# A change to a kernel

A Trainium2 kernel in raw Bass. Each change is traced through the code before it is run; then its result is given, and at the end why.

## The inputs

From the reference program:

~~~python
kernel_name = 'mk_gnn_preln_d2_gnn_r64_ad88f1'
~~~

The reference program's inputs, by name, type and shape:

~~~text
x: float32 [100000, 128]
src: int32 [125000]
dst: int32 [125000]
L0_gnn_W1: float32 [256, 128]
L0_gnn_b1: float32 [128]
L0_gnn_W2: float32 [128, 128]
L0_gnn_b2: float32 [128]
L1_gnn_W_in: float32 [128, 128]
L1_gnn_b_in: float32 [128]
L1_gnn_W_out: float32 [128, 128]
L1_gnn_b_out: float32 [128]
L1_gnn_w_ih: float32 [384, 256]
L1_gnn_w_hh: float32 [384, 128]
L1_gnn_b_ih: float32 [384]
L1_gnn_b_hh: float32 [384]
~~~

## The kernel

This version passes the check below. Parts that the changes do not touch are left out, as marked.

~~~python
from contextlib import ExitStack
import concourse.bass as bass
from concourse import mybir
P = 128
D = 128
TILES = 3
GROUP = TILES * P
UN = 8
PEEL = 3
U = 8
BIG = 3.0e38
EPS = 1e-5
F32 = mybir.dt.float32
F16 = mybir.dt.float16
BF16 = mybir.dt.bfloat16
I32 = mybir.dt.int32
# ... lines 17 to 23 left out
    rounds = -(-n_edges // P)
# ... lines 25 to 35 left out
    def slot(self, depth, back=0):
        return (self.c - back) % depth
    def count(self, per=1, back=0):
        return (self.i * UN + (self.c - back + 1)) * per
    def landed(self, turns, back=0, per=16):
        return (self.i * (UN // turns) + ((self.c - back) // turns + 1)) * per
def loop(eng, turns, stages):
    for n in range(PEEL * UN):
        for lag, stage in stages:
            if n >= lag:
                stage(Step(0, n - lag))
    with eng.Fori(0, turns) as i:
        for n in range(PEEL * UN, (PEEL + 1) * UN):
            for lag, stage in stages:
                stage(Step(i, n - lag))
    for n in range(max(lag for lag, _ in stages)):
        for lag, stage in stages:
            if n < lag:
                stage(Step(turns, PEEL * UN + n - lag))
def build(nc, n_nodes, n_edges, x, src, dst, weights, out):
    G, COLS, ROUNDS, TC = sizes(n_nodes, n_edges)
    CHUNKS = ROUNDS * G
    TMAX = P * TC
    PAD_KEY = 2 * n_nodes
    NO_LIST = float(1 << 20)
    lists = [nc.dram_tensor(f"lists_{by}", ((CHUNKS + 1) * P, 4), F16, kind="Internal").ap() for by in ("dst", "src")]
# ... lines 62 to 66 left out
    with ctx:
        def sb(name, shape, dt):
            return ctx.enter_context(nc.sbuf_tensor(name, shape, dt))
        def ps(name, shape, dt=F32):
            return ctx.enter_context(nc.psum_tensor(name, shape, dt))
        def sem(name):
            return ctx.enter_context(nc.semaphore(name))
        ones_f = sb("ones_f", [P, P], F32)
        ones_b = sb("ones_b", [P, P], BF16)
        ident_f = sb("ident_f", [P, P], F32)
        before = sb("before", [P, P], BF16)
# ... lines 78 to 82 left out
        looped = sb("looped", [P, 1], F32)
        rounds_i = sb("rounds_i", [P, 1], I32)
        n_turns = sb("n_turns", [P, 1], I32)
        with ExitStack() as prep:
            def tb(name, shape, dt):
                return prep.enter_context(nc.sbuf_tensor(name, shape, dt))
# ... lines 89 to 108 left out
            B = tb("B", [P, 4, G], BF16)
# ... lines 110 to 126 left out
            rank_ps = [prep.enter_context(nc.psum_tensor(f"rank_ps{k}", [P, 512], F32)) for k in range(2)]
# ... lines 128 to 233 left out
                        pe.wait_ge(sems["onehot"], i * N + n + 1)
                        nc.tensor.matmul(rank_ps[n % 2][:, 0:G], before[:, :], B[:, n % 4, :],
                                         start=False, stop=False, skip_group_check=True).then_inc(sems["rank"], 1)
# ... lines 237 to 255 left out
            def _(v):
                done = [0]
                def link(ins):
                    done[0] += 1
                    ins.then_inc(s_v, 1)
                    v.wait_ge(s_v, done[0])
# ... lines 262 to 319 left out
                def rank(sems, chain):
                    N = 2 * U * 2
                    PER = 9
                    def onehot(n, i):
# ... lines 324 to 326 left out
                        V.tensor_scalar(B[:, n % 4, :], iota_g[:, :], kb8[:, h, k, u:u + 1], None, ALU.is_equal).then_inc(sems["onehot"], 1)
                    def read(n, i):
                        h, u, k = n // (2 * U), n // 2 % U, n % 2
                        v.wait_ge(sems["rank"], i * N + n + 1)
# ... lines 331 to 372 left out
                rank(rank_sems[0], s_chain[0])
# ... lines 374 to 378 left out
                with v.If(rmax > 1):
# ... lines 380 to 382 left out
                    rank(rank_sems[1], s_chain[1])
# ... lines 384 to 395 left out
                link(V.tensor_scalar(tt[:, 2, :], tt[:, 6, :], -1.0, float(CHUNKS), ALU.mult, ALU.add))
                link(V.tensor_tensor(tt[:, 2, :], tt[:, 2, :], tt[:, 7, :], ALU.mult))
                link(V.tensor_tensor(tt[:, 6, :], tt[:, 6, :], tt[:, 2, :], ALU.add))
                link(V.tensor_copy(ti[:, 0, :], tt[:, 4, :]))
                link(V.tensor_copy(rounds_i[:, :], red[:, 4:5]))
                link(V.tensor_copy(ti[:, 1, :], tt[:, 6, :]))
                link(V.tensor_scalar(kept_i[:, 4:5], ends[:, G - 1:G], float(UN), None, ALU.add))
                link(V.tensor_scalar(kept_i[:, 5:6], kept_i[:, 4:5], 3, None, ALU.arith_shift_right))
                link(V.tensor_scalar(n_turns[:, 0:1], kept_i[:, 5:6], -float(PEEL), None, ALU.add))
                V.memset(ti[:, 2, :], 0).then_inc(s_tab, 1)
        layer_max(nc, locals())
        layer_gru(nc, locals())
def layer_max(nc, env):
    G, TMAX, n_nodes, weights, lists = (env[k] for k in ("G", "TMAX", "n_nodes", "weights", "lists"))
    x, x1_dram, h1_dram, step_dram, stepf_dram = (env[k] for k in ("x", "x1_dram", "h1_dram", "step_dram", "stepf_dram"))
    ones_f, ones_b, ident_f, n_turns, looped, rounds_i = (env[k] for k in ("ones_f", "ones_b", "ident_f", "n_turns", "looped", "rounds_i"))
    NPAD = (G + 1) * GROUP
    max_turns = TMAX // UN - PEEL
    with ExitStack() as ctx:
        def sb(name, shape, dt=F32):
            return ctx.enter_context(nc.sbuf_tensor(name, shape, dt))
        def ps(name, shape, dt=F32):
            return ctx.enter_context(nc.psum_tensor(name, shape, dt))
        def sem(name):
            return env["ctx"].enter_context(nc.semaphore(name))
        w1a = sb("w1a", [P, D])
        w1b = sb("w1b", [P, D])
# ... lines 423 to 442 stand in the diff
        place = sb("place", [P, 2, P + 2], F16)
        dplace = sb("dplace", [P, 2, P + 1], F16)
        sorted4 = sb("sorted4", [P, 2, 4])
# ... lines 446 to 452 stand in the diff
        mv = sb("mv", [P, 2, 5, 2])
        std = sb("std", [P, 2, 5])
# ... lines 455 to 472 stand in the diff
        mv1 = sb("mv1", [P, 2, 3, 2])
        std1 = sb("std1", [P, 2, 3])
        rs1 = sb("rs1", [P, 2, 3])
        nm1 = sb("nm1", [P, 2, 3])
        h1s = sb("h1s", [P, 4, GROUP])
        ps_k = ps("ps_k", [P, 512])
        ps_t = ps("ps_t", [P, 512])
# ... lines 480 to 490 stand in the diff
        block = ctx.enter_context(nc.Block())
        def turns_of(eng):
            return eng.value_load(n_turns[0:1, 0:1], min_val=1, max_val=max_turns)
        def after(eng, name, st, per=1, back=0):
            if st.past(back):
                eng.wait_ge(S[name], st.count(per, back))
        def landed(eng, sems, st, back=0, per=16):
            if st.past(back):
                eng.wait_ge(sems[st.slot(len(sems), back)], st.landed(len(sems), back, per))
        @block.sync
        def _(sp):
            for tile, src in ((w1a, weights["W1"][0:D, :]), (w1b, weights["W1"][D:2 * D, :]), (w2, weights["W2"]),
                              (b1, weights["b1"].rearrange("(p o) -> p o", o=1)), (b2, weights["b2"].rearrange("(p o) -> p o", o=1))):
                sp.dma_start(tile[:, :], src).then_inc(S["weights"], 16)
            sp.dma_start(step_row[:, :, :], step_dram[0:2, :].rearrange("(o k) t -> o k t", o=1)).then_inc(S["weights"], 16)
            sp.dma_start(step_f[:, :, :], stepf_dram.rearrange("(o k) t -> o k t", o=1).broadcast_to([P, 3, TMAX])).then_inc(S["weights"], 16)
            sp.wait_ge(S["weights"], 7 * 16)
# ... lines 508 to 515 stand in the diff
                sp.dma_start(x3[:, st.slot(UN), :, :],
                             x[bass.ds(base, GROUP), :].rearrange("(p t) d -> p t d", t=TILES)).then_inc(d_x[st.slot(4)], 16)
            def rows_out(st):
                base = sp.value_load(step_row[0:1, 0, bass.ds(st.t, 1)], min_val=0, max_val=NPAD - GROUP)
                for name, sems, tile, dram in (("x1", d_x1, x1s, x1_dram), ("h1", d_h1, h1s, h1_dram)):
                    after(sp, name, st, per=1 if name == "x1" else 3)
# ... lines 522 to 528 stand in the diff
        @block.gpsimd
# ... lines 530 to 543 stand in the diff
                             pattern=[[-1, P]], channel_multiplier=1).then_inc(S["const"], 1)
            turns = turns_of(pool)
            def gather(st):
                after(pool, "idx", st, per=3)
                after(pool, "h", st, per=5, back=4)
                pool.sem_inc(S["go"], 1)
                for q in range(2):
# ... lines 551 to 572 stand in the diff
                A.activation(std[:, st.slot(2), :], mv[:, st.slot(2), :, 1], ACT.Sqrt, bias=eps[:, :]).then_inc(S["std"], 1)
# ... lines 574 to 580 stand in the diff
                                 scale=rs[:, st.slot(4), q:q + 1]).then_inc(S["h"], 1)
# ... lines 582 to 610 stand in the diff
                A.activation(std1[:, st.slot(2), :], mv1[:, st.slot(2), :, 1], ACT.Sqrt, bias=eps[:, :]).then_inc(S["std1"], 1)
            def normalize1(st):
                after(act, "rs1", st, per=2)
                landed(act, d_h1, st, back=4)
# ... lines 615 to 628 stand in the diff
                after(pe, "srt", st, per=2, back=2)
                T.matmul(ps_k[:, 0:P], rep[:, st.slot(2), :], ident_h[:, :], start=True, stop=False)
                T.matmul(ps_k[:, 0:P], ident_h[:, :], half_before[:, :], start=False, stop=True).then_inc(S["key"], 1)
            def sort(st):
# ... lines 633 to 688 stand in the diff
            done = [0]
            def link(ins):
                done[0] += 1
# ... lines 692 to 729 stand in the diff
                                       op0=ALU.mult, op1=ALU.add).then_inc(S["idx"], 1)
                V.tensor_scalar(idx[:, st.slot(4), 1:2], sorted4[:, s2, 2:3], step_f[:, 0, bass.ds(st.t, 1)], float(NPAD - 1),
                                ALU.add, ALU.min).then_inc(S["idx"], 1)
                after(v, "oh", st, back=UN)
                V.scalar_tensor_tensor(out=last_loc[:, st.slot(UN), :], in0=sorted4[:, s2, 3:4], scalar=0.0, in1=sorted4[:, s2, 2:3],
                                       op0=ALU.not_equal, op1=ALU.mult).then_inc(S["idx"], 1)
            def statistics(st):
                s2 = st.slot(2)
                landed(v, d_x, st)
                landed(v, d_gat, st, per=32)
                after(v, "mv", st, per=5, back=2)
# ... lines 741 to 788 stand in the diff
                landed(v, d_x1, st, back=4)
                after(v, "h1", st, per=3, back=4)
                v.sem_inc(S["go"], 1)
                with v.If(has_loops > 0):
                    V.tensor_tensor(x1s[:, st.slot(4), :], x_rows, ps_o[:, 0:GROUP], ALU.add).then_inc(S["x1"], 1)
                with v.Else():
                    after(v, "x1", st, back=1)
                    V.tensor_scalar(raw[:, 0, :], ps_o[:, 0:GROUP], -BIG / 2, None, ALU.is_gt).then_inc(S["raw"], 1)
                    v.wait_ge(S["raw"], st.count(2) - 1)
# ... lines 798 to 807 stand in the diff
                for q in range(3):
                    V.bn_aggr(mv1[:, st.slot(2), q, :], stats1[:, st.slot(2), q, :]).then_inc(S["mv1"], 1)
            def scales1(st):
# ... lines 811 to 821 stand in the diff
    ones_b, ident_f, n_turns, looped, rounds_i = (env[k] for k in ("ones_b", "ident_f", "n_turns", "looped", "rounds_i"))
    NPAD = (G + 1) * GROUP
    H3 = 3 * D
    max_turns = TMAX // UN - PEEL
    with ExitStack() as ctx:
        def sb(name, shape, dt=F32):
            return ctx.enter_context(nc.sbuf_tensor("g_" + name, shape, dt))
        def ps(name):
            return ctx.enter_context(nc.psum_tensor("gp_" + name, [P, 512], F32))
        w_in = sb("w_in", [P, D])
        w_out = sb("w_out", [P, D])
        w_ih = sb("w_ih", [P, 3, 2 * D])
        w_hh = sb("w_hh", [P, 3, D])
        w_ihT = sb("w_ihT", [P, 2, H3])
        lhs = sb("lhs", [P, 3, H3])
        b_side = sb("b_side", [P, 2])
        b_ih = sb("b_ih", [P, 3])
        b_hh = sb("b_hh", [P, 3])
        b_gate = sb("b_gate", [P, 4])
        c_gate = sb("c_gate", [P, 2, 3])
        c_sum = sb("c_sum", [P, 3])
        c_pick = sb("c_pick", [P, 2, TILES, 2 * TILES])
        c_rows = sb("c_rows", [2 * TILES, TILES, H3])
        step_row = sb("step_row", [1, 2, TMAX], I32)
        step_f = sb("step_f", [P, 3, TMAX])
        own_part = sb("own_part", [P, TMAX])
        looped_i = sb("looped_i", [P, 1], I32)
        iota_loc = sb("iota_loc", [P, TILES, P])
        ent = sb("ent", [P, UN, 2, 4], F16)
        idx = sb("idx", [P, 4, 2], I32)
        rows = sb("rows", [P, 4, 2, D])
        part = sb("part", [P, 4, 2, 2, D], F16)
        onehot = sb("onehot", [P, 2, 2, GROUP], F16)
        ones_h = sb("ones_h", [P, 1], F16)
        h_rows = sb("h_rows", [P, 4, TILES * D])
        x_rows = sb("x_rows", [P, 4, TILES * D])
        hT = sb("hT", [P, UN, GROUP])
# ... lines 859 to 875 left out
        ps_s0, ps_s1, ps_r, ps_z, ps_nh, ps_ni, ps_t, ps_o = (ps(q) for q in ("s0", "s1", "r", "z", "nh", "ni", "t", "o"))
# ... lines 877 to 879 left out
        S = {q: env["ctx"].enter_context(nc.semaphore(f"g_{q}")) for q in names}
        d_ent, d_gat, d_h, d_x, d_out = ([env["ctx"].enter_context(nc.semaphore(f"g_{q}{k}")) for k in range(depth)]
# ... lines 882 to 884 left out
        def turns_of(eng):
            return eng.value_load(n_turns[0:1, 0:1], min_val=1, max_val=max_turns)
        def after(eng, name, st, per=1, back=0):
            if st.past(back):
                eng.wait_ge(S[name], st.count(per, back))
        def landed(eng, sems, st, back=0, per=16):
# ... lines 891 to 893 left out
        def _(sp):
            def load(tile, src):
                sp.dma_start(tile, src).then_inc(S["weights"], 16)
            load(w_in[:, :], weights["W_in"])
            load(w_out[:, :], weights["W_out"])
            load(w_ih[:, :, :], weights["w_ih"].rearrange("(g p) j -> p g j", p=P))
            load(w_hh[:, :, :], weights["w_hh"].rearrange("(g p) j -> p g j", p=P))
            load(b_side[:, 0:1], weights["b_in"].rearrange("(p o) -> p o", o=1))
            load(b_side[:, 1:2], weights["b_out"].rearrange("(p o) -> p o", o=1))
            for tile, name in ((b_ih, "b_ih"), (b_hh, "b_hh")):
                for g in range(3):
                    load(tile[:, g:g + 1], weights[name][g * D:(g + 1) * D].rearrange("(p o) -> p o", o=1))
            load(step_row[:, :, :], step_dram[0:2, :].rearrange("(o k) t -> o k t", o=1))
            load(step_f[:, :, :], stepf_dram.rearrange("(o k) t -> o k t", o=1).broadcast_to([P, 3, TMAX]))
            sp.wait_ge(S["weights"], N_LOADS * 16)
            turns = turns_of(sp)
            def base_of(st):
                return sp.value_load(step_row[0:1, 0, bass.ds(st.t, 1)], min_val=0, max_val=NPAD - GROUP)
            def group_rows(dram, base):
# ... lines 913 to 918 stand in the diff
                    sp.dma_start(ent[:, st.slot(UN), k, :], lists[k][bass.ds(chunk * P, P), :]).then_inc(d_ent[st.slot(4)], 16)
            def h_in(st):
                base = base_of(st)
                after(sp, "tn", st, back=4)
                sp.sem_inc(S["go"], 1)
                after(sp, "sum", st, per=2, back=4)
                sp.dma_start(h_rows[:, st.slot(4), :], group_rows(h1_dram, base)).then_inc(d_h[st.slot(4)], 16)
            def x_in(st):
                base = base_of(st)
                after(sp, "out", st, back=4)
                sp.dma_start(x_rows[:, st.slot(4), :], group_rows(x1_dram, base)).then_inc(d_x[st.slot(4)], 16)
            def rows_out(st):
                base = base_of(st)
                after(sp, "out", st)
                landed(sp, d_out, st, back=1)
                sp.dma_start(group_rows(out, base), out_rows[:, st.slot(4), :]).then_inc(d_out[st.slot(2)], 16)
            loop(sp, turns, [(0, entries_in), (5, h_in), (11, x_in), (15, rows_out)])
            landed(sp, d_out, Step(turns, PEEL * UN - 1))
            sp.sem_inc(S["go"], 1)
        @block.gpsimd
        def _(pool):
            G_ = nc.gpsimd
            G_.iota(iota_loc[:, :, :], pattern=[[1, TILES], [TILES, P]], base=1, channel_multiplier=0,
                    allow_small_or_imprecise_dtypes=True).then_inc(S["const"], 1)
            G_.memset(ones_h[:, :], 1.0).then_inc(S["const"], 1)
            pool.wait_ge(S["prep"], 12 + 2 * TILES)
            turns = turns_of(pool)
            def gather(st):
# ... lines 947 to 949 left out
                pool.sem_inc(S["go"], 1)
# ... lines 951 to 954 left out
            def low_part(st):
                after(pool, "high", st)
                after(pool, "agg", st, back=4)
                G_.tensor_tensor(part[:, st.slot(4), 1, :, :], rows[:, st.slot(4), :, :], part[:, st.slot(4), 0, :, :],
                                 ALU.subtract).then_inc(S["low"], 1)
            def blend(st):
                s2 = st.slot(2)
                after(pool, "n", st)
                after(pool, "e", st, back=2)
                G_.tensor_tensor(d[:, s2, :], hT[:, st.slot(UN), :], n[:, st.slot(4), :], ALU.subtract).then_inc(S["d"], 1)
# ... lines 965 to 967 left out
                G_.tensor_tensor(e[:, s2, :], z[:, st.slot(4), :], d[:, s2, :], ALU.mult).then_inc(S["e"], 1)
            loop(pool, turns, [(12, blend), (6, low_part), (3, gather)])
        @block.scalar
        def _(act):
            A = nc.scalar
            act.wait_ge(S["prep"], 12 + 2 * TILES)
            turns = turns_of(act)
            def high_part(st):
                landed(act, d_gat, st, per=32)
                after(act, "agg", st, back=4)
                A.copy(part[:, st.slot(4), 0, :, :], rows[:, st.slot(4), :, :]).then_inc(S["high"], 1)
# ... lines 979 to 998 left out
            def columns(st):
# ... lines 1000 to 1004 left out
        def _(pe):
            T = nc.tensor
            pe.wait_ge(S["weights"], N_LOADS * 16)
            for g in range(3):
                for side in range(2):
                    T.transpose((ps_r, ps_z)[side][:, g * D:(g + 1) * D], w_ih[:, g, side * D:(side + 1) * D], ident_f[:, :])
                mm = T.transpose(ps_nh[:, g * D:(g + 1) * D], w_hh[:, g, :], ident_f[:, :])
# ... lines 1012 to 1019 left out
            for side in range(2):
                for g in range(3):
                    mm = T.matmul(ps_o[:, side * 3 + g:side * 3 + g + 1], w_ihT[:, side, g * D:(g + 1) * D], b_side[:, side:side + 1],
# ... lines 1023 to 1025 left out
            turns = turns_of(pe)
            has_loops = pe.value_load(looped_i[0:1, 0:1], min_val=0, max_val=1)
            def turn_h(st):
                landed(pe, d_h, st)
                after(pe, "mT1", st, back=1)
                for q in range(TILES):
                    mm = T.transpose(ps_t[:, q * P:(q + 1) * P], h_rows[:, st.slot(4), q * D:(q + 1) * D], ident_f[:, :])
                mm.then_inc(S["tn"], 1)
            def turn_mean(k):
                def stage(st):
# ... lines 1036 to 1040 left out
                    for q in range(TILES + k):
                        mm = T.transpose(ps_t[:, q * P:(q + 1) * P], mean[:, st.slot(2), (k * TILES + q) * D:(k * TILES + q + 1) * D], ident_f[:, :])
                    mm.then_inc(S[f"tm{k}"], 1)
                return stage
            def aggregate(st):
# ... lines 1046 to 1049 left out
                for k in range(2):
                    for t in range(TILES):
                        chosen = onehot[:, st.slot(2), k, t * P:(t + 1) * P]
                        for q in range(2):
                            T.matmul(ps_s[k][:, t * D:(t + 1) * D], chosen, part[:, st.slot(4), q, k, :], start=(q == 0), stop=(q == 1),
                                     skip_group_check=True)
                        mm = T.matmul(ps_s[k][:, GROUP + t:GROUP + t + 1], chosen, ones_h[:, :], start=True, stop=True, skip_group_check=True)
                mm.then_inc(S["agg"], 1)
            def gates(st):
                s2 = st.slot(2)
# ... lines 1060 to 1065 left out
                def gate(bank, g, sides, name, corrected):
                    for q, side in enumerate(sides):
                        last = q == len(sides) - 1 and not corrected
                        mm = T.matmul(bank[:, 0:GROUP], lhs[:, side, g * D:(g + 1) * D], moving[side], start=(q == 0), stop=last)
                    if corrected:
                        for t in range(TILES):
                            mm = T.matmul(bank[:, t * P:(t + 1) * P], c_rows[:, t, g * D:(g + 1) * D], mT1[0:2 * TILES, s2, GROUP:GROUP + P],
                                          start=False, stop=True, skip_group_check=True)
                    mm.then_inc(S[name], 1)
                pe.sem_inc(S["go"], 1)
# ... lines 1076 to 1096 left out
            def link(ins):
                done[0] += 1
                ins.then_inc(S["prep"], 1)
                v.wait_ge(S["prep"], done[0])
# ... lines 1101 to 1150 left out
                v.sem_inc(S["go"], 1)
# ... lines 1152 to 1236 left out
~~~

## The check

Each version is built for the chip and then run in the instruction-level simulator with its race detector on. The run must end, and the outputs must be finite and agree with the reference within bounds. A version can fail by a data race, a semaphore race, a deadlock, NaN or inf, wrong values, a read of memory that it has not written, or a refusal by the build. The simulator fills memory that was never written with NaN and refuses most reads of bytes that still belong to an earlier tile.

## Change 1, to the kernel above

~~~diff
--- before.py
+++ after.py
@@ -423,20 +423,23 @@
         w2 = sb("w2", [P, D])
         b1 = sb("b1", [P, 1])
         b2 = sb("b2", [P, 1])
-        b2_self = sb("b2_self", [P, 1])
+        w1d = sb("w1d", [P, D])
+        b1_own = sb("b1_own", [P, 1])
+        no_own = sb("no_own", [P, 1])
+        gap = sb("gap", [P, 1])
         eps = sb("eps", [P, 1])
-        minus_big = sb("minus_big", [P, 1])
-        tmp1 = sb("tmp1", [P, 2])
+        rounds_f = sb("rounds_f", [P, 1])
+        general_f = sb("general_f", [P, 1])
         looped_i = sb("looped_i", [P, 1], I32)
+        general_i = sb("general_i", [P, 1], I32)
         step_row = sb("step_row", [1, 2, TMAX], I32)
         step_f = sb("step_f", [P, 3, TMAX])
         ones_h = sb("ones_h", [P, P], F16)
         ident_h = sb("ident_h", [P, P], F16)
         half_before = sb("half_before", [P, P], F16)
         iota_n = sb("iota_n", [P, P + 2])
-        iota_loc = sb("iota_loc", [P, TILES, P], BF16)
-        iota_locf = sb("iota_locf", [P, TILES, P])
-        ent = sb("ent", [P, 4, 4], F16)
+        iota_loc = sb("iota_loc", [P, TILES, P])
+        ent = sb("ent", [P, UN, 4], F16)
         rep = sb("rep", [P, 2, P], F16)
         junk = sb("junk", [P, 2, P])
         rank = sb("rank", [P, 2])
@@ -446,7 +449,7 @@
         reset = sb("reset", [P, UN, P])
         idx = sb("idx", [P, 4, 2], I32)
         last_loc = sb("last_loc", [P, UN, 1])
-        carry = sb("carry", [P, UN, 1])
+        carry = sb("carry", [P, 1])
         x3 = sb("x3", [P, UN, TILES, D])
         xg = sb("xg", [P, 4, 2, D])
         stats = sb("stats", [P, 2, 5, 6])
@@ -455,18 +458,18 @@
         rs = sb("rs", [P, 4, 5])
         nm = sb("nm", [P, 4, 5])
         h = sb("h", [P, 2, 5, D])
-        diff = sb("diff", [P, 2, D])
-        hT = sb("hT", [P, 2, GROUP])
-        eT = sb("eT", [P, 2, 2 * P])
-        hid = sb("hid", [P, 2, 512])
-        own = sb("own", [P, 4, GROUP])
+        hT = sb("hT", [P, 2, 5 * P])
+        hid = sb("hid", [P, 4, 5 * P])
         runmax = sb("runmax", [P, 2, P])
+        reached = sb("reached", [P, 2, P])
+        gain = sb("gain", [P, 2, P])
         part = sb("part", [P, 2, 3, D], BF16)
         rest = sb("rest", [P, 2, D])
         onehot = sb("onehot", [P, 2, GROUP], BF16)
-        absent = sb("absent", [P, 2, GROUP])
-        found = sb("found", [P, 2, GROUP])
         resT = sb("resT", [P, 2, GROUP])
+        absent = sb("absent", [P, GROUP])
+        found = sb("found", [P, GROUP])
+        kept = sb("kept_max", [P, 2, GROUP])
         raw = sb("raw", [P, 2, GROUP])
         x1s = sb("x1s", [P, 4, GROUP])
         stats1 = sb("stats1", [P, 2, 3, 6])
@@ -480,11 +483,11 @@
         ps_e = ps("ps_e", [P, 512])
         ps_h = ps("ps_h", [P, 512])
         ps_m = ps("ps_m", [P, 512])
+        ps_g = ps("ps_g", [P, 512])
         ps_x = ps("ps_x", [P, 512])
-        ps_p = ps("ps_p", [P, 512])
         ps_o = ps("ps_o", [P, 512])
-        names = ("weights const prep rep key rank pe dp sorted srt idx bn mv std rs h diff tn te hT hidep hide msge "
-                 "scan scT hi r1 mid lo oh self t3 ext t1 t2 cont O x1 bn1 mv1 std1 rs1 h1 raw carry go").split()
+        names = ("weights const prep rep key rank pe dp sorted srt idx bn mv std rs h tn te hT hidep hide msge "
+                 "scan most gain scT hi r1 mid lo oh seen t1 t2 cont ext res O x1 bn1 mv1 std1 rs1 h1 raw carry go").split()
         S = {n: sem(f"a_{n}") for n in names}
         d_ent, d_x, d_gat = ([sem(f"a_{n}{q}") for q in range(4)] for n in ("ent_in", "x_in", "gathered"))
         d_x1, d_h1 = ([sem(f"a_{n}{q}") for q in range(2)] for n in ("x1_out", "h1_out"))
@@ -508,8 +511,10 @@
             turns = turns_of(sp)
             def entries_in(st):
                 chunk = sp.value_load(step_row[0:1, 1, bass.ds(st.t, 1)], min_val=0, max_val=env["CHUNKS"])
-                after(sp, "sorted", st, back=4)
-                sp.dma_start(ent[:, st.slot(4), :], lists[0][bass.ds(chunk * P, P), :]).then_inc(d_ent[st.slot(4)], 16)
+                after(sp, "rep", st, back=4)
+                sp.sem_inc(S["go"], 1)
+                after(sp, "sorted", st, back=UN)
+                sp.dma_start(ent[:, st.slot(UN), :], lists[0][bass.ds(chunk * P, P), :]).then_inc(d_ent[st.slot(4)], 16)
             def x_in(st):
                 base = sp.value_load(step_row[0:1, 0, bass.ds(st.t, 1)], min_val=0, max_val=NPAD - GROUP)
                 after(sp, "x1", st, back=UN)
@@ -522,7 +527,7 @@
                     landed(sp, sems, st, back=1)
                     sp.dma_start(dram[bass.ds(base, GROUP), :].rearrange("(p t) d -> p (t d)", t=TILES),
                                  tile[:, st.slot(4), :]).then_inc(sems[st.slot(2)], 16)
-            loop(sp, turns, [(0, entries_in), (4, x_in), (12, rows_out)])
+            loop(sp, turns, [(0, entries_in), (6, x_in), (15, rows_out)])
             for sems in (d_x1, d_h1):
                 landed(sp, sems, Step(turns, PEEL * UN - 1))
                 sp.sem_inc(S["carry"], 1)
@@ -530,14 +535,13 @@
         def _(pool):
             G_ = nc.gpsimd
             G_.iota(iota_n[:, :], pattern=[[1, P + 2]], base=-1, channel_multiplier=0, allow_small_or_imprecise_dtypes=True).then_inc(S["const"], 1)
-            G_.iota(iota_locf[:, :, :], pattern=[[1, TILES], [TILES, P]], base=1, channel_multiplier=0,
+            G_.iota(iota_loc[:, :, :], pattern=[[1, TILES], [TILES, P]], base=1, channel_multiplier=0,
                     allow_small_or_imprecise_dtypes=True).then_inc(S["const"], 1)
             G_.memset(ones_h[:, :], 1.0).then_inc(S["const"], 1)
             G_.memset(eps[:, :], EPS).then_inc(S["const"], 1)
-            G_.memset(minus_big[:, :], -BIG).then_inc(S["const"], 1)
             G_.memset(half_before[:, :], -0.5).then_inc(S["const"], 1)
-            G_.memset(resT[:, :, :], 0.0).then_inc(S["const"], 1)
-            pool.wait_ge(S["const"], 7)
+            G_.memset(kept[:, :, :], 0.0).then_inc(S["const"], 1)
+            pool.wait_ge(S["const"], 6)
             G_.affine_select(out=half_before[:, :], in_=half_before[:, :], compare_op=ALU.is_gt, fill=0.0, base=0,
                              pattern=[[-1, P]], channel_multiplier=1).then_inc(S["const"], 1)
             G_.affine_select(out=ident_h[:, :], in_=ones_h[:, :], compare_op=ALU.is_equal, fill=0.0, base=0,
@@ -551,22 +555,19 @@
                     G_.indirect_dma_start(out=xg[:, st.slot(4), q, :], out_offset=None, in_=x[:, :],
                                           in_offset=bass.IndirectOffsetOnAxis(ap=idx[:, st.slot(4), q:q + 1], axis=0)
                                           ).then_inc(d_gat[st.slot(4)], 16)
-            def difference(st):
-                after(pool, "h", st, per=5)
-                after(pool, "te", st, back=2)
-                G_.tensor_tensor(diff[:, st.slot(2), :], h[:, st.slot(2), 3, :], h[:, st.slot(2), 4, :], ALU.subtract).then_inc(S["diff"], 1)
             def low_part(st):
                 after(pool, "mid", st)
                 after(pool, "ext", st, back=2)
                 G_.tensor_tensor(part[:, st.slot(2), 2, :], rest[:, st.slot(2), :], part[:, st.slot(2), 1, :], ALU.subtract).then_inc(S["lo"], 1)
-            loop(pool, turns, [(6, difference), (3, gather), (8, low_part)])
+            loop(pool, turns, [(6, gather), (11, low_part)])
         @block.scalar
         def _(act):
             A = nc.scalar
             turns = turns_of(act)
             act.wait_ge(S["weights"], 7 * 16)
-            act.wait_ge(S["const"], 9)
-            act.wait_ge(S["prep"], 2)
+            act.wait_ge(S["const"], 8)
+            act.wait_ge(S["prep"], 9)
+            general = act.value_load(general_i[0:1, 0:1], min_val=0, max_val=1)
             def deviation(st):
                 after(act, "mv", st, per=5)
                 after(act, "rs", st, per=2, back=2)
@@ -574,7 +575,6 @@
             def normalize(st):
                 after(act, "rs", st, per=2)
                 after(act, "te", st, back=2)
-                after(act, "diff", st, back=2)
                 for q in range(5):
                     rows = x3[:, st.slot(UN), q, :] if q < 3 else xg[:, st.slot(4), q - 3, :]
                     A.activation(h[:, st.slot(2), q, :], rows, ACT.Relu, bias=nm[:, st.slot(4), q:q + 1],
@@ -582,29 +582,30 @@
             def columns(st):
                 after(act, "tn", st)
                 after(act, "hidep", st, back=2)
-                A.copy(hT[:, st.slot(2), :], ps_t[:, 0:GROUP]).then_inc(S["hT"], 1)
+                A.copy(hT[:, st.slot(2), 0:4 * P], ps_t[:, :]).then_inc(S["hT"], 1)
                 after(act, "te", st)
-                after(act, "scT", st, back=2)
-                A.copy(eT[:, st.slot(2), :], ps_e[:, 0:2 * P]).then_inc(S["hT"], 1)
-            def hidden_e(st):
+                A.copy(hT[:, st.slot(2), 4 * P:5 * P], ps_e[:, 0:P]).then_inc(S["hT"], 1)
+            def hidden(st):
                 after(act, "hidep", st)
-                after(act, "msge", st, back=2)
-                A.activation(hid[:, st.slot(2), :], ps_h[:, :], ACT.Relu, bias=b1[:, :]).then_inc(S["hide"], 1)
-            def self_message(st):
-                after(act, "scan", st)
-                after(act, "t3", st, back=4)
-                A.activation(own[:, st.slot(4), :], ps_m[:, 0:GROUP], ACT.Identity, bias=b2_self[:, :]).then_inc(S["self"], 1)
+                after(act, "ext", st, back=4)
+                A.activation(hid[:, st.slot(4), 0:4 * P], ps_h[:, :], ACT.Relu, bias=b1_own[:, :], scale=looped[:, :]).then_inc(S["hide"], 1)
+                A.activation(hid[:, st.slot(4), 4 * P:5 * P], ps_e[:, P:2 * P], ACT.Relu, bias=b1[:, :]).then_inc(S["hide"], 1)
             def high_part(st):
                 after(act, "scT", st)
                 after(act, "ext", st, back=2)
-                A.copy(part[:, st.slot(2), 0, :], ps_e[:, 256:384]).then_inc(S["hi"], 1)
+                A.copy(part[:, st.slot(2), 0, :], ps_g[:, 0:P]).then_inc(S["hi"], 1)
             def middle_part(st):
                 after(act, "r1", st)
                 A.copy(part[:, st.slot(2), 1, :], rest[:, st.slot(2), :]).then_inc(S["mid"], 1)
-            def absence(st):
+            def results(st):
                 after(act, "ext", st)
-                after(act, "t2", st, back=2)
-                A.activation(absent[:, st.slot(2), :], ps_p[:, 0:GROUP], ACT.Identity, bias=minus_big[:, :], scale=BIG).then_inc(S["t1"], 1)
+                after(act, "O", st, back=2)
+                A.activation(resT[:, st.slot(2), :], ps_x[:, 0:GROUP], ACT.Identity, bias=b2[:, :]).then_inc(S["res"], 1)
+                act.sem_inc(S["go"], 1)
+                with act.If(general > 0):
+                    after(act, "seen", st)
+                    after(act, "t2", st, back=1)
+                    A.activation(absent[:, :], ps_o[:, 0:GROUP], ACT.Identity, bias=no_own[:, :], scale=gap[:, :]).then_inc(S["t1"], 1)
             def deviation1(st):
                 after(act, "mv1", st, per=3)
                 after(act, "rs1", st, per=2, back=2)
@@ -615,14 +616,16 @@
                 for q in range(3):
                     A.activation(h1s[:, st.slot(4), q * D:(q + 1) * D], x1s[:, st.slot(4), q * D:(q + 1) * D], ACT.Relu,
                                  bias=nm1[:, st.slot(2), q:q + 1], scale=rs1[:, st.slot(2), q:q + 1]).then_inc(S["h1"], 1)
-            loop(act, turns, [(12, normalize1), (8, self_message), (9, absence), (7, hidden_e), (6, normalize), (6, columns), (8, high_part),
-                              (8, middle_part), (11, deviation1), (5, deviation)])
+            loop(act, turns, [(11, high_part), (8, deviation), (14, deviation1), (9, columns), (12, results), (8, normalize), (11, middle_part),
+                              (14, normalize1), (9, hidden)])
         @block.tensor
         def _(pe):
             T = nc.tensor
             turns = turns_of(pe)
             pe.wait_ge(S["weights"], 7 * 16)
-            pe.wait_ge(S["const"], 9)
+            pe.wait_ge(S["const"], 8)
+            pe.wait_ge(S["prep"], 9)
+            general = pe.value_load(general_i[0:1, 0:1], min_val=0, max_val=1)
             def keys(st):
                 after(pe, "rep", st)
                 after(pe, "rank", st, back=1)
@@ -633,56 +636,58 @@
                 after(pe, "dp", st)
                 landed(pe, d_ent, st)
                 after(pe, "srt", st, per=2, back=1)
-                s2, e4 = st.slot(2), ent[:, st.slot(4), :]
+                s2, e4 = st.slot(2), ent[:, st.slot(UN), :]
                 T.matmul(ps_k[:, 256:259], place[:, s2, 1:P + 1], e4[:, 0:3], start=True, stop=True)
                 T.matmul(ps_k[:, 259:260], dplace[:, s2, 1:P + 1], e4[:, 2:3], start=True, stop=True)
                 T.matmul(ps_k[:, P:2 * P], rep[:, s2, :], dplace[:, s2, 0:P], start=True, stop=True).then_inc(S["sorted"], 1)
             def turn_rows(st):
                 after(pe, "h", st, per=5)
                 after(pe, "hT", st, per=2, back=1)
-                for q in range(3):
-                    mm = T.transpose(ps_t[:, q * P:(q + 1) * P], h[:, st.slot(2), q, :], ident_f[:, :])
+                for q in range(4):
+                    mm = T.transpose(ps_t[:, q * P:(q + 1) * P], h[:, st.slot(2), (0, 1, 2, 4)[q], :], ident_f[:, :])
                 mm.then_inc(S["tn"], 1)
-            def turn_edges(st):
-                after(pe, "diff", st)
-                after(pe, "hT", st, per=2, back=1)
-                after(pe, "hi", st, back=3)
-                after(pe, "r1", st, back=3)
-                T.transpose(ps_e[:, 0:P], h[:, st.slot(2), 4, :], ident_f[:, :])
-                T.transpose(ps_e[:, P:2 * P], diff[:, st.slot(2), :], ident_f[:, :]).then_inc(S["te"], 1)
+                after(pe, "hide", st, per=2, back=1)
+                T.transpose(ps_e[:, 0:P], h[:, st.slot(2), 3, :], ident_f[:, :]).then_inc(S["te"], 1)
             def mlp(st):
                 after(pe, "hT", st, per=2)
-                after(pe, "hide", st, back=1)
+                after(pe, "hide", st, per=2, back=1)
                 s2 = st.slot(2)
-                T.matmul(ps_h[:, 0:GROUP], w1a[:, :], hT[:, s2, 0:GROUP], start=True, stop=True, skip_group_check=True)
-                T.matmul(ps_h[:, GROUP:512], w1a[:, :], eT[:, s2, 0:P], start=True, stop=False, skip_group_check=True)
-                T.matmul(ps_h[:, GROUP:512], w1b[:, :], eT[:, s2, P:2 * P], start=False, stop=True, skip_group_check=True).then_inc(S["hidep"], 1)
-            def mlp2(st):
-                after(pe, "hide", st)
-                after(pe, "scan", st, back=1)
-                after(pe, "self", st, back=1)
-                T.matmul(ps_m[:, :], w2[:, :], hid[:, st.slot(2), :], start=True, stop=True).then_inc(S["msge"], 1)
-            def turn_messages(st):
-                after(pe, "scan", st)
+                T.matmul(ps_h[:, :], w1a[:, :], hT[:, s2, 0:4 * P], start=True, stop=True)
+                T.matmul(ps_e[:, P:2 * P], w1d[:, :], hT[:, s2, 3 * P:4 * P], start=True, stop=False)
+                T.matmul(ps_e[:, P:2 * P], w1b[:, :], hT[:, s2, 4 * P:5 * P], start=False, stop=True).then_inc(S["hidep"], 1)
+            def messages(st):
+                after(pe, "hide", st, per=2)
+                after(pe, "gain", st, back=1)
+                T.matmul(ps_m[:, 0:2 * P], w2[:, :], hid[:, st.slot(4), 3 * P:5 * P], start=True, stop=True).then_inc(S["msge"], 1)
+            def turn_gains(st):
+                after(pe, "gain", st)
                 after(pe, "hi", st, back=1)
                 after(pe, "r1", st, back=1)
-                T.transpose(ps_e[:, 256:384], runmax[:, st.slot(2), :], ident_f[:, :]).then_inc(S["scT"], 1)
+                T.transpose(ps_g[:, 0:P], gain[:, st.slot(2), :], ident_f[:, :]).then_inc(S["scT"], 1)
             def spread(st):
                 after(pe, "lo", st)
                 after(pe, "oh", st)
-                after(pe, "t2", st, back=1)
+                after(pe, "res", st, back=1)
+                T.matmul(ps_x[:, 0:GROUP], w2[:, :], hid[:, st.slot(4), 0:GROUP], start=True, stop=False)
                 for q in range(3):
-                    T.matmul(ps_x[:, 0:GROUP], part[:, st.slot(2), q, :], onehot[:, st.slot(2), :], start=(q == 0), stop=(q == 2))
-                T.matmul(ps_p[:, 0:GROUP], ones_b[:, :], onehot[:, st.slot(2), :], start=True, stop=True).then_inc(S["ext"], 1)
+                    mm = T.matmul(ps_x[:, 0:GROUP], part[:, st.slot(2), q, :], onehot[:, st.slot(2), :], start=False, stop=(q == 2))
+                mm.then_inc(S["ext"], 1)
             def turn_results(st):
-                after(pe, "t3", st)
-                after(pe, "cont", st)
                 after(pe, "x1", st, back=1)
-                for q in range(3):
-                    mm = T.transpose(ps_o[:, q * P:(q + 1) * P], resT[:, st.slot(2), q * P:(q + 1) * P], ident_f[:, :])
-                mm.then_inc(S["O"], 1)
-            loop(pe, turns, [(9, spread), (10, turn_results), (7, mlp), (6, turn_rows), (1, keys), (2, sort), (6, turn_edges),
-                             (8, turn_messages), (7, mlp2)])
+                pe.sem_inc(S["go"], 1)
+                with pe.If(general > 0):
+                    T.matmul(ps_o[:, 0:GROUP], ones_b[:, :], onehot[:, st.slot(2), :], start=True, stop=True).then_inc(S["seen"], 1)
+                    after(pe, "t1", st)
+                    after(pe, "cont", st)
+                    for q in range(3):
+                        mm = T.transpose(ps_o[:, q * P:(q + 1) * P], kept[:, st.slot(2), q * P:(q + 1) * P], ident_f[:, :])
+                    mm.then_inc(S["O"], 1)
+                with pe.Else():
+                    after(pe, "res", st)
+                    for q in range(3):
+                        mm = T.transpose(ps_o[:, q * P:(q + 1) * P], resT[:, st.slot(2), q * P:(q + 1) * P], ident_f[:, :])
+                    mm.then_inc(S["O"], 1)
+            loop(pe, turns, [(9, turn_rows), (10, messages), (12, spread), (4, sort), (9, mlp), (10, turn_gains), (12, turn_results), (3, keys)])
         @block.vector
         def _(v):
             V = nc.vector
@@ -692,38 +697,46 @@
                 ins.then_inc(S["prep"], 1)
                 v.wait_ge(S["prep"], done[0])
             v.wait_ge(S["weights"], 7 * 16)
-            v.wait_ge(S["const"], 9)
-            link(V.tensor_scalar(tmp1[:, 0:1], looped[:, :], -1.0, BIG, ALU.add, ALU.mult))
-            link(V.tensor_tensor(b2_self[:, :], b2[:, :], tmp1[:, 0:1], ALU.add))
+            v.wait_ge(S["const"], 8)
+            link(V.tensor_scalar(no_own[:, :], looped[:, :], -1.0, BIG, ALU.add, ALU.mult))
+            link(V.tensor_scalar(gap[:, :], no_own[:, :], -1.0, None, ALU.mult))
+            link(V.tensor_tensor(b1_own[:, :], b1[:, :], looped[:, :], ALU.mult))
+            link(V.tensor_tensor(w1d[:, :], w1a[:, :], w1b[:, :], ALU.subtract))
             link(V.tensor_copy(looped_i[:, :], looped[:, :]))
+            link(V.tensor_copy(rounds_f[:, :], rounds_i[:, :]))
+            link(V.tensor_scalar(rounds_f[:, :], rounds_f[:, :], 1.5, None, ALU.is_gt))
+            link(V.tensor_scalar(general_f[:, :], looped[:, :], 0.0, rounds_f[:, :], ALU.is_equal, ALU.max))
+            link(V.tensor_copy(general_i[:, :], general_f[:, :]))
             turns = turns_of(v)
-            rounds = v.value_load(rounds_i[0:1, 0:1], min_val=1, max_val=env["ROUNDS"])
+            general = v.value_load(general_i[0:1, 0:1], min_val=0, max_val=1)
             has_loops = v.value_load(looped_i[0:1, 0:1], min_val=0, max_val=1)
             def repeat_places(st):
                 landed(v, d_ent, st)
                 after(v, "sorted", st, back=2)
-                V.tensor_scalar(rep[:, st.slot(2), :], ones_h[:, :], ent[:, st.slot(4), 2:3], None, ALU.mult).then_inc(S["rep"], 1)
+                V.tensor_scalar(rep[:, st.slot(2), :], ones_h[:, :], ent[:, st.slot(UN), 2:3], None, ALU.mult).then_inc(S["rep"], 1)
             def rank_edges(st):
                 s2 = st.slot(2)
                 after(v, "key", st)
-                after(v, "sorted", st, back=1)
                 after(v, "pe", st, back=2)
-                V.tensor_scalar(junk[:, s2, :], ps_k[:, 0:P], ent[:, st.slot(4), 2:3], 0.0, ALU.is_lt, ALU.add,
+                V.tensor_scalar(junk[:, s2, :], ps_k[:, 0:P], ent[:, st.slot(UN), 2:3], 0.0, ALU.is_lt, ALU.add,
                                 accum_out=rank[:, s2:s2 + 1]).then_inc(S["rank"], 1)
+            def lanes(st):
+                s2 = st.slot(2)
                 after(v, "rank", st)
                 after(v, "sorted", st, back=2)
                 V.tensor_scalar(place[:, s2, :], iota_n[:, :], rank[:, s2:s2 + 1], None, ALU.is_equal).then_inc(S["pe"], 1)
+            def lane_changes(st):
                 after(v, "pe", st)
-                V.tensor_tensor(dplace[:, s2, :], place[:, s2, 1:P + 2], place[:, s2, 0:P + 1], ALU.subtract).then_inc(S["dp"], 1)
+                V.tensor_tensor(dplace[:, st.slot(2), :], place[:, st.slot(2), 1:P + 2], place[:, st.slot(2), 0:P + 1],
+                                ALU.subtract).then_inc(S["dp"], 1)
+            def sorted_edges(st):
+                after(v, "sorted", st)
+                after(v, "idx", st, per=3, back=2)
+                V.tensor_copy(sorted4[:, st.slot(2), :], ps_k[:, 256:260]).then_inc(S["srt"], 1)
+                after(v, "scan", st, back=UN)
+                V.tensor_scalar(reset[:, st.slot(UN), :], ps_k[:, P:2 * P], 0.0, -BIG, ALU.is_gt, ALU.mult).then_inc(S["srt"], 1)
             def row_numbers(st):
                 s2 = st.slot(2)
-                after(v, "sorted", st)
-                after(v, "idx", st, per=3, back=2)
-                V.tensor_copy(sorted4[:, s2, :], ps_k[:, 256:260]).then_inc(S["srt"], 1)
-                after(v, "scan", st, back=UN)
-                V.tensor_scalar(reset[:, st.slot(UN), :], ps_k[:, P:2 * P], 0.0, -BIG, ALU.is_gt, ALU.mult).then_inc(S["srt"], 1)
-                after(v, "cont", st, back=UN)
-                V.tensor_copy(carry[:, st.slot(UN), :], step_f[:, 2, bass.ds(st.t, 1)]).then_inc(S["carry"], 1)
                 after(v, "srt", st, per=2)
                 landed(v, d_gat, st, back=4, per=32)
                 V.scalar_tensor_tensor(out=idx[:, st.slot(4), 0:1], in0=sorted4[:, s2, 0:1], scalar=256.0, in1=sorted4[:, s2, 1:2],
@@ -741,48 +754,56 @@
                 for q in range(5):
                     rows = x3[:, st.slot(UN), q, :] if q < 3 else xg[:, st.slot(4), q - 3, :]
                     V.bn_stats(stats[:, s2, q, :], rows).then_inc(S["bn"], 1)
+            def averages(st):
                 after(v, "bn", st, per=5)
                 after(v, "std", st, back=2)
                 v.sem_inc(S["go"], 1)
                 for q in range(5):
-                    V.bn_aggr(mv[:, s2, q, :], stats[:, s2, q, :]).then_inc(S["mv"], 1)
+                    V.bn_aggr(mv[:, st.slot(2), q, :], stats[:, st.slot(2), q, :]).then_inc(S["mv"], 1)
             def scales(st):
                 after(v, "std", st)
                 after(v, "h", st, per=5, back=4)
                 V.reciprocal(rs[:, st.slot(4), :], std[:, st.slot(2), :]).then_inc(S["rs"], 1)
+            def shifts(st):
                 v.wait_ge(S["rs"], st.count(2) - 1)
                 V.scalar_tensor_tensor(out=nm[:, st.slot(4), :], in0=mv[:, st.slot(2), :, 0], scalar=-1.0, in1=rs[:, st.slot(4), :],
                                        op0=ALU.mult, op1=ALU.mult).then_inc(S["rs"], 1)
             def run_maximum(st):
                 after(v, "msge", st)
+                after(v, "most", st, back=2)
+                V.tensor_tensor_scan(out=runmax[:, st.slot(2), :], data0=reset[:, st.slot(UN), :], data1=ps_m[:, P:2 * P],
+                                     initial=0.0, op0=ALU.add, op1=ALU.max).then_inc(S["scan"], 1)
+            def with_own(st):
+                after(v, "scan", st)
+                after(v, "gain", st, back=2)
+                V.scalar_tensor_tensor(out=reached[:, st.slot(2), :], in0=ps_m[:, 0:P], scalar=no_own[:, :], in1=runmax[:, st.slot(2), :],
+                                       op0=ALU.add, op1=ALU.max).then_inc(S["most"], 1)
+            def gains(st):
+                after(v, "most", st)
                 after(v, "scT", st, back=2)
-                V.tensor_tensor_scan(out=runmax[:, st.slot(2), :], data0=reset[:, st.slot(UN), :], data1=ps_m[:, GROUP:512],
-                                     initial=0.0, op0=ALU.add, op1=ALU.max).then_inc(S["scan"], 1)
+                V.tensor_tensor(gain[:, st.slot(2), :], reached[:, st.slot(2), :], ps_m[:, 0:P], ALU.subtract).then_inc(S["gain"], 1)
             def remainder(st):
                 after(v, "hi", st)
                 after(v, "lo", st, back=2)
-                V.tensor_tensor(rest[:, st.slot(2), :], ps_e[:, 256:384], part[:, st.slot(2), 0, :], ALU.subtract).then_inc(S["r1"], 1)
+                V.tensor_tensor(rest[:, st.slot(2), :], ps_g[:, 0:P], part[:, st.slot(2), 0, :], ALU.subtract).then_inc(S["r1"], 1)
             def one_hot(st):
                 after(v, "ext", st, back=2)
-                V.tensor_scalar(onehot[:, st.slot(2), :], iota_locf[:, :, :].rearrange("p t r -> p (t r)"), last_loc[:, st.slot(UN), :],
+                V.tensor_scalar(onehot[:, st.slot(2), :], iota_loc[:, :, :].rearrange("p t r -> p (t r)"), last_loc[:, st.slot(UN), :],
                                 None, ALU.is_equal).then_inc(S["oh"], 1)
-            def add_absence(st):
-                after(v, "t1", st)
-                after(v, "t3", st, back=2)
-                V.scalar_tensor_tensor(out=found[:, st.slot(2), :], in0=ps_x[:, 0:GROUP], scalar=b2[:, :], in1=absent[:, st.slot(2), :],
-                                       op0=ALU.add, op1=ALU.add).then_inc(S["t2"], 1)
-                after(v, "t2", st)
-                after(v, "self", st)
-                after(v, "O", st, back=2)
-                V.tensor_tensor(resT[:, st.slot(2), :], found[:, st.slot(2), :], own[:, st.slot(4), :], ALU.max).then_inc(S["t3"], 1)
-                after(v, "t3", st)
+            def chunk_maximum(st):
                 v.sem_inc(S["go"], 1)
-                with v.If(rounds > 1):
+                with v.If(general > 0):
+                    after(v, "res", st)
+                    after(v, "t1", st)
+                    after(v, "carry", st, back=1)
+                    V.tensor_copy(carry[:, :], step_f[:, 2, bass.ds(st.t, 1)]).then_inc(S["carry"], 1)
                     after(v, "cont", st, back=1)
-                    V.scalar_tensor_tensor(out=resT[:, st.slot(2), :], in0=resT[:, st.slot(2, 1), :], scalar=carry[:, st.slot(UN), :],
-                                           in1=resT[:, st.slot(2), :], op0=ALU.add, op1=ALU.max).then_inc(S["cont"], 1)
-                with v.Else():
-                    v.sem_inc(S["cont"], 1)
+                    V.tensor_tensor(found[:, :], resT[:, st.slot(2), :], absent[:, :], ALU.add).then_inc(S["t2"], 1)
+                    after(v, "t2", st)
+                    after(v, "carry", st)
+                    after(v, "O", st, back=2)
+                    V.scalar_tensor_tensor(out=kept[:, st.slot(2), :], in0=kept[:, st.slot(2, 1), :], scalar=carry[:, :],
+                                           in1=found[:, :], op0=ALU.add, op1=ALU.max).then_inc(S["cont"], 1)
             def add_x(st):
                 x_rows = x3[:, st.slot(UN), :, :].rearrange("p t d -> p (t d)")
                 after(v, "O", st)
@@ -798,10 +819,12 @@
                     V.tensor_tensor(raw[:, 1, :], ps_o[:, 0:GROUP], raw[:, 0, :], ALU.mult).then_inc(S["raw"], 1)
                     v.wait_ge(S["raw"], st.count(2))
                     V.tensor_tensor(x1s[:, st.slot(4), :], x_rows, raw[:, 1, :], ALU.add).then_inc(S["x1"], 1)
+            def statistics1(st):
                 after(v, "x1", st)
                 after(v, "mv1", st, per=3, back=2)
                 for q in range(3):
                     V.bn_stats(stats1[:, st.slot(2), q, :], x1s[:, st.slot(4), q * D:(q + 1) * D]).then_inc(S["bn1"], 1)
+            def averages1(st):
                 after(v, "bn1", st, per=3)
                 after(v, "std1", st, back=2)
                 v.sem_inc(S["go"], 1)
@@ -811,11 +834,14 @@
                 after(v, "std1", st)
                 after(v, "h1", st, per=3, back=2)
                 V.reciprocal(rs1[:, st.slot(2), :], std1[:, st.slot(2), :]).then_inc(S["rs1"], 1)
+            def shifts1(st):
                 v.wait_ge(S["rs1"], st.count(2) - 1)
                 V.scalar_tensor_tensor(out=nm1[:, st.slot(2), :], in0=mv1[:, st.slot(2), :, 0], scalar=-1.0, in1=rs1[:, st.slot(2), :],
                                        op0=ALU.mult, op1=ALU.mult).then_inc(S["rs1"], 1)
-            loop(v, turns, [(11, add_x), (12, scales1), (6, scales), (3, row_numbers), (2, rank_edges), (1, repeat_places), (5, statistics),
-                            (8, remainder), (8, one_hot), (7, run_maximum), (9, add_absence)])
+            loop(v, turns, [(13, add_x), (11, remainder), (8, scales), (13, statistics1), (8, shifts), (14, scales1), (13, averages1),
+                            (14, shifts1), (10, run_maximum), (4, sorted_edges), (10, with_own), (11, one_hot), (10, gains), (3, rank_edges),
+                            (5, row_numbers), (3, lanes), (2, repeat_places), (7, statistics), (3, lane_changes), (7, averages),
+                            (12, chunk_maximum)])
 def layer_gru(nc, env):
     G, TMAX, weights, lists, out = (env[k] for k in ("G", "TMAX", "weights", "lists", "out"))
     x1_dram, h1_dram, step_dram, stepf_dram = (env[k] for k in ("x1_dram", "h1_dram", "step_dram", "stepf_dram"))
@@ -913,6 +939,8 @@
                 return dram[bass.ds(base, GROUP), :].rearrange("(p t) d -> p (t d)", t=TILES)
             def entries_in(st):
                 chunk = sp.value_load(step_row[0:1, 1, bass.ds(st.t, 1)], min_val=0, max_val=env["CHUNKS"])
+                after(sp, "idx", st, back=4)
+                sp.sem_inc(S["go"], 1)
                 after(sp, "oh", st, per=2, back=UN)
                 after(sp, "idx", st, back=4)
                 for k in range(2):
~~~

### Trace

1. The diff in order.
 - SBUF names: `w1d`, `b1_own`, `no_own`, `gap`, `general_i` and others are added. `ent` goes to 8 slots, `hid` to 4, `carry` to one. `diff`, `eT`, `own` go.
 - PSUM: `ps_p` is replaced by `ps_g`. Semaphores `most gain seen res` come in; `diff self t3` go.
 - SP: `entries_in` waits on `rep` back 4 and `sorted` back 8. Lags are 0, 6, 15.
 - Pool: const count 7/9 becomes 6/8, `difference` goes, lags are 6 and 11.
 - ACT: `columns`, `hidden`, `results` and a `general` branch.
 - PE: `ps_e` holds one transpose and the edge hidden layer, `spread` starts with w2·hid, `turn_results` branches, and the stage list is reordered.
 - Vector: 9 prep links, stages split, `after(v, "sorted", st, back=1)` dropped from `rank_edges`, new list.
 - GRU `entries_in`: an `idx` wait and a `go` increment come before the `oh` wait.

2. Setup counts. Pool issues iota, iota, and memsets of `ones_h`, `eps`, `half_before`, `kept`: 6, then two selects: 8. The links are `no_own`, `gap`, `b1_own`, `w1d`, `looped_i`, `rounds_f` twice, `general_f`, `general_i`: 9. ACT and PE wait for 9 before reading `general_i`. Closed.

3. Arithmetic. The old edge input was w1a·h4 + w1b·(h3−h4). The new one is (w1a−w1b)·h4 + w1b·h3, with h4 in `hT` block 3 and h3 in block 4. With loops, gain = max(run, own) − own, and `ps_x` adds own back. Without loops, own is relu(0) = 0 and `no_own` = −BIG, so gain = run; unseen nodes receive −BIG through `absent`. The algebra holds. The value of `step_f` row 2 is in lines left out, so kept + carry cannot be checked for overflow.

4. `ent` and DMA semaphores. `entries_in(st)` shares `d_ent[st%4]` with st−4. `rep(st-4)` follows the vector wait for that load, so it has fully landed. Is x_in(st) ordered after x_in(st−4) landed? For st = 4, SP has passed rep(6), made at vector step 8, after statistics(0) at step 7. For st ≥ 8, x1(st−8) is made at step st+5, after statistics(st−4) at step st+3. Closed.

5. `ps_e`, `ps_h`, `ps_t`. te(st) waits for hT(st−1) and `hide` back 1; mlp(st) waits for both hT increments of st. No ACT read of these banks is open when PE writes. `ps_m`: messages(st) waits for gain(st−1), the last vector reader. `ps_g`: turn_gains waits for `hi` and `r1` back 1, and `remainder` waits for `hi`, so ACT and vector take turns. Closed.

6. `onehot` now has a late reader, the `seen` matmul, while `one_hot` waits only for `ext` back 2. Can one_hot(2) overwrite slot 0 before seen(0) reads it? At step 13 the vector list starts with add_x(0), which waits for O(0), issued after seen(0) on PE. The ordering comes from that wait. Closed. `hid` slot reuse is covered by `ext` back 4.

7. `ps_k`, one bank: keys writes 0:128, sort writes 128:260. The old PE order per step was keys(n−1), then sort(n−2). The next PE write after sort(0) was keys(2), with `after(pe, "srt", st, per=2, back=2)`, meaning srt(0): an exact guard. The new order is sort(n−4) before keys(n−3), with the guard unchanged.
 - Step 4 on PE: turn_rows, messages and the rest do not exist yet (lags 9 to 12). sort(0) waits for dp(0). keys(1) waits for rep(1) and rank(0); `srt` back 2 is not past.
 - Vector step 3 runs rank_edges(0), lanes(0), repeat_places(1), lane_changes(0). Once dp(0) has arrived, rep(1) and rank(0) were already issued ahead of it. keys(1) can follow sort(0) directly.
 - Vector step 4: sorted_edges(0) waits for sorted(0) and reads `ps_k[:, 256:260]`, then `ps_k[:, P:2 * P]`.
 So the vector reads `ps_k` while PE may write `ps_k[:, 0:P]`. Does another wait separate them? Not at step 4. At step 5 keys(2) waits for srt(0) only, while sorted_edges(1) reads. The same holds up to step 9. The PSUM page of the Trainium skill says two engines on one bank and quadrant at once collide even at disjoint columns.

8. Do later steps share the fault? From step 10, turn_gains(n−10) stands between sort and keys on PE and waits for `gain`, which vector issues after sorted_edges(n−4). The steady state is therefore covered; steps 4 to 9 are not.

9. The dropped `sorted` back 1 in rank_edges: key(st) now comes after sort(st−1) on PE, so that read is covered. sort(st) waits for dp(st), after the rank. Closed.

10. The `general` branch, step 12. PE turn_results(0) waits for `cont`(0), and keys(9) comes after it. Vector rank_edges(9) waits for key(9) and precedes chunk_maximum(0), which makes cont(0). That is a cycle: PE waits for vector and vector for PE. It closes only if `general` is 1 (no loops, or more than one round). The inputs do not show which. With `general` 0, PE waits for `res`(0), which ACT makes in `results` after ext(0), and no cycle forms.

11. GRU: `idx` back 4 moves ahead of the `oh` wait, and that same wait already stood after it. No new requirement arises.

12. Ranking. The unordered bank access in `ps_k` at step 4 depends on no input and is met first. The deadlock at step 12 needs `general` set. What could spare the race is a detector that compares bytes only, since the columns are disjoint. The forecast is a PSUM bank conflict between keys(1) and sorted_edges(0), with the deadlock as second candidate.

Verdict before the run: it fails with a data race (chance of passing: 23 in 100).

### Result

The version failed with a data race.

~~~text
PsumBankConflict: PSUM bank conflict (core 0): DVE READ(ps_k) and the earlier PE WRITE(ps_k) both use PSUM bank 0, partitions 0-31, and nothing orders them: the earlier instruction is PE instruction #970 and engine DVE is only synchronized with PE instructions through #968.
Prior Instruction I-6084 :  PE Matmult out=[dt.float32@ps_k_set:[[512, 128], [1, 128]]] in=[dt.float16@half_before_set:[[128, 128], [1, 128]], dt.float16@ident_h_set:[[128, 128], [1, 128]]] start_tensor_calc=False stop_tensor_calc=True tile_size=(128, 128) tile_position=(0, 0)  update:S[a_key]++1
Current Instruction I-8018 : DVE TensorCopy wait:S[a_sorted]>=1 out=[dt.float32@sorted4_set:[[8, 128], [1, 4]]] in=[dt.float32@ps_k_set+256:[[512, 128], [1, 4]]]  update:S[a_srt]++1
~~~

## Trying a fix

Step 7 found it: #970 closes keys(1), #968 is sort(0)'s last matmul, and the DVE copy is sorted_edges(0), reading bank 0. The repair must make keys wait for `srt` back 1. Step 10's deadlock is mended too, by putting keys before turn_results.

~~~diff
--- before.py
+++ after.py
@@ -630,5 +630,5 @@
                 after(pe, "rep", st)
                 after(pe, "rank", st, back=1)
-                after(pe, "srt", st, per=2, back=2)
+                after(pe, "srt", st, per=2, back=1)
                 T.matmul(ps_k[:, 0:P], rep[:, st.slot(2), :], ident_h[:, :], start=True, stop=False)
                 T.matmul(ps_k[:, 0:P], ident_h[:, :], half_before[:, :], start=False, stop=True).then_inc(S["key"], 1)
@@ -688,5 +688,5 @@
                         mm = T.transpose(ps_o[:, q * P:(q + 1) * P], resT[:, st.slot(2), q * P:(q + 1) * P], ident_f[:, :])
                     mm.then_inc(S["O"], 1)
-            loop(pe, turns, [(9, turn_rows), (10, messages), (12, spread), (4, sort), (9, mlp), (10, turn_gains), (12, turn_results), (3, keys)])
+            loop(pe, turns, [(9, turn_rows), (10, messages), (12, spread), (4, sort), (9, mlp), (10, turn_gains), (3, keys), (12, turn_results)])
         @block.vector
         def _(v):
~~~

Both reads of `sorted_edges(n-4)` now precede keys(n-3). Vector lists `sorted_edges` before `rank_edges`, and needs only sort(n-4) and messages(n-10) from PE's same step, both ahead of keys, so the new wait can end. With `general` set, rank_edges(9) gets key(9) before turn_results(0) waits for `cont`. No memory is added. The remaining risk is a fault in left-out lines or a value error in the rewritten mathematics. Chance of passing: 84 in 100.

The patched version passed the check.

The run confirms the forecast: no bank conflict, new fault or value error showed, though the patched version was not run on a chip. The `srt` back 1 wait cures the race and gives up the overlap of keys(st) with sorted_edges(st−1) in steps 4 to 9; from step 10 the `gain` wait of turn_gains already orders the two. The try's sentence that keys "must" wait for `srt` back 1 says too much. By the lists, putting keys(n−3) ahead of sort(n−4) with `srt` back 2 kept would also order the accesses, because vector's sorted_edges(n−4) waits for sorted(n−4) before rank_edges(n−3) reads; this was not run. The reordering was not tested alone, nor is `general` = 1 shown to have run. By the lists, moving `chunk_maximum` to between `gains` and `rank_edges` would also break that cycle; ahead of `gains` it would make a new one, since turn_gains stands before turn_results on PE.

## Why change 1 failed

The deciding rule is bank × 32-partition quadrant, given by the PSUM page of the Trainium skill. By that page, a TensorE write that overlaps a VectorE read there raises an error and mostly corrupts the read even at disjoint columns, so a chip is exposed whenever the two overlap in time (not run). Before the change PE ran keys(st) ahead of sort(st−1), so `srt` back 2 covered the latest unread sort.

For the second fault the rule is that two in-order queues deadlock when each waits for an increment that stands behind the other's wait.

The trace in hindsight. The forecast in the trace was right, and step 7 decided it. One phrase there is false: "At step 5 keys(2) waits for srt(0) only". keys(2) also waits for rep(2) and rank(1), but both are issued at vector step 4, before sorted_edges(1), so the finding stands.

The first result settles the doubt in step 12 about a detector that compares bytes only: it reports a bank and partitions.

The cycle in step 10 follows from the printed lists when `general` is 1; whether the inputs set it is not shown. The patched version lacks it, because `keys` now precedes `turn_results`. Step 3 left the `step_f` overflow open on left-out lines.

To carry over. When a software-pipelined stage list is reordered and two stages write one PSUM bank, even at different columns, recompute the `back` of each guard from the new neighbour on that engine, starting in the prologue where later stages do not yet add waits.
